# A change to a kernel

A Trainium2 kernel in Tile. Each change is traced through the code before it is run; then its result is given, and at the end why.

## The inputs

The reference program's inputs, by name, type and shape:

~~~text
x: float32 [1, 128, 256]
ctx_768: float32 [1, 12544, 192]
L0_xattn_Wq: float32 [256, 256]
L0_xattn_bq: float32 [256]
L0_xattn_Wk: float32 [192, 256]
L0_xattn_bk: float32 [256]
L0_xattn_Wv: float32 [192, 256]
L0_xattn_bv: float32 [256]
L0_xattn_W1: float32 [256, 512]
L0_xattn_b1: float32 [512]
L0_xattn_W2: float32 [512, 256]
L0_xattn_b2: float32 [256]
L0_attn_c_attn_w: float32 [256, 768]
L0_attn_c_attn_b: float32 [768]
L0_attn_c_proj_w: float32 [256, 256]
L0_attn_c_proj_b: float32 [256]
L0_ffn_Wg: float32 [256, 8]
L0_ffn_bg: float32 [8]
L0_ffn_W1: float32 [8, 256, 1024]
L0_ffn_b1: float32 [8, 1024]
L0_ffn_W2: float32 [8, 1024, 256]
L0_ffn_b2: float32 [8, 256]
L1_xattn_Wq: float32 [256, 1024]
L1_xattn_Wk: float32 [192, 1024]
L1_xattn_Wv: float32 [192, 1024]
L1_xattn_Wo: float32 [1024, 256]
L1_xattn_bo: float32 [256]
L1_attn_W: float32 [256, 256]
L1_ffn_router_kernel_DE: float32 [256, 8]
L1_ffn_kernel_gating_EDF: float32 [8, 256, 512]
L1_ffn_kernel_up_EDF: float32 [8, 256, 512]
L1_ffn_kernel_down_EFD: float32 [8, 512, 256]
~~~

## The kernel

This version passes the check below. Parts that the changes do not touch are left out, as marked.

~~~python
from contextlib import ExitStack, contextmanager
import concourse.bass as bass
import concourse.tile as tile
from concourse import mybir
from concourse.masks import make_identity
from concourse._compat import with_exitstack
F32 = mybir.dt.float32
AF = mybir.ActivationFunctionType
ALU = mybir.AluOpType
AX = mybir.AxisListType
P = 128
D = 256
C = 192
SK = 12544
NH = 16
NE = 8
KB = 512
SB = 1024
# ... lines 19 to 25 left out
def perceiver(ctx: ExitStack, tc: tile.TileContext, a: dict, out: bass.AP):
    nc = tc.nc
    const = ctx.enter_context(tc.tile_pool(name="const", bufs=1))
    ring = ctx.enter_context(tc.tile_pool(name="ring", bufs=RING))
    xp = ctx.enter_context(tc.tile_pool(name="xp", bufs=2))
    small = ctx.enter_context(tc.tile_pool(name="small", bufs=4))
    banks = {}
    @contextmanager
    def psum_pool(name, w):
        with tc.tile_pool(name=name, bufs=2, space=bass.MemoryType.PSUM) as pool:
            banks["pool"], banks["w"] = pool, w
            yield pool
    def ps_s(name):
        return banks["pool"].tile([P, 2, KB], F32, tag="s", name=name)
    def ps_w(name):
        return banks["pool"].tile([P, KB], F32, tag="w", name=name, bufs=banks["w"])
    def slot(name):
        return ring.tile([P, 2 * KB], F32, tag="p", name=name)
    def slot_weight(name, ap):
        k, n = ap.shape
# ... lines 46 to 48 left out
    ps_wide, ps_t, ps_mm = ps_s, ps_w, ps_w
    def weight(pool, name, ap, tag=None):
        k, n = ap.shape
# ... lines 52 to 54 left out
    def context_weight(pool, name, ap):
        n = ap.shape[1]
        lo = pool.tile([P, n], F32, tag=name + "_lo", name=name + "_lo")
        hi = pool.tile([P, n], F32, tag=name + "_hi", name=name + "_hi")
        nc.sync.dma_start(lo, ap[0:P, :])
        nc.sync.dma_start(hi[0:64, :], ap[P:C, :])
        nc.sync.dma_start(hi[64:P, :], ap[P:C, :])
        return lo, hi
# ... lines 63 to 77 left out
    for u in range(2):
        nc.vector.tensor_reduce(
            parity[:, u : u + 1], headmask.rearrange("p (i u) -> p u i", u=2)[:, u, :], AX.X, ALU.add
# ... lines 81 to 94 left out
    def add_row(ps, off, n, start=False, rows=rows):
        nc.tensor.matmul(ps, ones[0:1, :], rows[0:1, off : off + n], start=start, stop=True)
# ... lines 97 to 99 left out
    def layernorm(x, name, bank=None):
# ... lines 101 to 106 left out
        if bank is None:
            table(AF.Exp, name + "_table")
# ... lines 109 to 112 left out
        return xn, transposed(xp, xn, 2, name + "T", tag="xnT", bank=bank)
    def transposed(pool, t, n, name, tag, bank=None, **kw):
        tT = pool.tile([P, n, P], F32, tag=tag, name=name, **kw)
        for g in range(0, n, 4):
            m = min(4, n - g)
            pt = ps_t(f"{name}_ps{g}") if bank is None else bank
# ... lines 119 to 122 left out
    def residual(x, ps, name):
        y = xp.tile([P, D], F32, tag="x", name=name)
        nc.vector.tensor_tensor(y, ps, x, ALU.add)
        return y
    def normalised(pool, acc, hd, name):
# ... lines 128 to 130 left out
        nc.vector.tensor_tensor(
            o, acc[:, :, 0:hd], rden.unsqueeze(2).to_broadcast([P, NH, hd]), ALU.mult
        )
        return o.rearrange("p h d -> p (h d)")
    NS = (SK + SB - 1) // SB
    def load_context(pool, name, s, bufs, queue=None, place=None):
        k0 = s * SB
        n = min(SB, SK - k0)
        h = n // 2
        if place is None:
            lo = pool.tile([P, SB], F32, tag="ctx_lo", name=name + "_lo", bufs=bufs)
            hi = pool.tile([P, SB // 2], F32, tag="ctx_hi", name=name + "_hi", bufs=bufs)
        else:
            lo, hi = place(name + "_lo"), place(name + "_hi")
        queue = queue or nc.sync
        queue.dma_start(lo[:, :n], a["ctxT"][0:P, k0 : k0 + n])
        for r in range(2):
            queue.dma_start(
# ... lines 149 to 166 stand in the diff
        def tiled():
            for kc in range(h // P):
                ks = slice(kc * P, (kc + 1) * P)
# ... lines 170 to 183 stand in the diff
        m = src.shape[1]
        for i in range(m):
            nc.tensor.transpose(pt[:, i * P : (i + 1) * P], src[:, i, :], ident)
        return pt[:, : m * P].rearrange("p (m q) -> p m q", q=P)
    def spread_column(dst, col):
        nc.tensor.transpose(dst, col.to_broadcast([P, P]), ident)
    def evacuated(i, dst, src):
        if i:
            nc.scalar.copy(dst, src)
        else:
            nc.vector.tensor_copy(dst, src)
    def router(logits, name, then=None):
        nmax = small.tile([P, 1], F32, tag="r_nmax", name=name + "_nmax")
        nc.vector.tensor_reduce(nmax, logits, AX.X, ALU.max, negate=True)
        pr = small.tile([P, NE], F32, tag="r_e", name=name + "_e")
        nc.scalar.activation(pr, logits, AF.Exp, bias=nmax)
        tot = small.tile([P, 1], F32, tag="r_tot", name=name + "_tot")
        nc.vector.tensor_reduce(tot, pr, AX.X, ALU.add)
        rtot = small.tile([P, 1], F32, tag="r_rtot", name=name + "_rtot")
        nc.vector.reciprocal(rtot, tot)
        if then is not None:
# ... lines 205 to 208 left out
        for i in range(2):
            m = small.tile([P, 1], F32, tag=f"r_m{i}", name=f"{name}_m{i}")
            nc.vector.tensor_reduce(m, prob, AX.X, ALU.max)
            at = small.tile([P, NE], F32, tag=f"r_at{i}", name=f"{name}_at{i}")
            nc.vector.scalar_tensor_tensor(at, prob, m, rank, ALU.is_equal, ALU.mult)
            first = small.tile([P, 1], F32, tag=f"r_first{i}", name=f"{name}_first{i}")
            nc.vector.tensor_reduce(first, at, AX.X, ALU.max)
            oh = small.tile([P, NE], F32, tag=f"r_oh{i}", name=f"{name}_oh{i}")
            nc.vector.tensor_scalar(oh, at, first, None, ALU.is_equal)
            best.append((m, oh))
            if i == 0:
                rest = small.tile([P, NE], F32, tag="r_rest", name=name + "_rest")
                nc.vector.scalar_tensor_tensor(rest, oh, -2.0, prob, ALU.mult, ALU.add)
                prob = rest
        return best
    def combined(best, ws, scale, name):
# ... lines 225 to 227 left out
        nc.vector.scalar_tensor_tensor(w2, best[1][1], ws[1], w, ALU.mult, ALU.add)
# ... lines 229 to 231 left out
    with tc.tile_pool(name="l0w", bufs=1) as lw:
# ... lines 233 to 238 left out
        with tc.tile_pool(name="l0x", bufs=1) as work, ExitStack() as ps0:
            pp = ps0.enter_context(psum_pool("ps0", 2))
            AHEAD, LAG = 4, 13
            NV = 5
            sbs = [(j, s) for j in range(2) for s in range(NS)]
            groups = [(m, g) for m, (j, s) in enumerate(sbs) for g in range(min(SB, SK - s * SB) // 256)]
            per_octet = len(groups) // 2
            first = [t % per_octet % 10 == 0 for t in range(len(groups))]
            last = [t + 1 == len(groups) or first[t + 1] for t in range(len(groups))]
            range_of, start_of = [], []
            for t in range(len(groups)):
                if first[t]:
                    start_of.append(t)
                range_of.append(len(start_of) - 1)
            last_of = [t for t in range(len(groups)) if last[t]]
            kTs, ps, mx, spreads, kept, os, deferred = {}, {}, {}, {}, {}, {}, {}
# ... lines 255 to 265 left out
            def queries(j, xnT, pq):
# ... lines 267 to 271 left out
                nc.vector.tensor_scalar(
                    qT, pq[:, :P], cols[:, COL_BQ + j : COL_BQ + j + 1], 0.25, ALU.add, ALU.mult
# ... lines 274 to 276 left out
            def bank_m(name):
                return pp.tile([P, KB], F32, tag="m", name=name, bufs=1)
            def bank_o(name):
                return pp.tile([P, KB], F32, tag="o", name=name, bufs=1)
# ... lines 281 to 284 left out
            def pieces(t):
# ... lines 286 to 289 left out
                if g == 0:
                    ctxs[m] = load_context(work, f"x0_ctx{m}", s, 2, None if m else nc.scalar)
                    kTs[m] = work.tile([P, SB], F32, tag="kT", name=f"x0_kT{m}", bufs=3)
                lo, hi, h = ctxs[m]
# ... lines 294 to 296 left out
                filling = t < LAG - 1 + AHEAD
                def keys_out(r, src):
                    dst = kTs[m][:, r * h : (r + 1) * h]
                    if filling:
                        nc.scalar.activation(dst, src[:, :h], AF.Identity, bias=bias)
                    else:
                        nc.vector.tensor_scalar(dst, src[:, :h], bias, None, ALU.add)
# ... lines 304 to 307 left out
                def first_half(kind, make, w, evacuate):
                    bank = spare if kind == "v" and m < 2 else None
                    unit = make(f"x0_{kind}{m}", w, ctxs[m], j, bank)
                    tiled, whole, out = work_of[kind]
                    tiled.append(unit[1])
                    whole.append(lambda: unit[2](0))
                    out.append(lambda: evacuate(0, unit[0][0]))
                    deferred[m, kind] = lambda: unit[2](1), lambda: evacuate(1, unit[0][1])
                def second_half(kind):
                    for part, f in zip(work_of[kind][1:], deferred.pop((m, kind))):
                        part.append(f)
                short = s == NS - 1
                if g == 0:
                    first_half("k", project_keys, xwk, keys_out)
                if g == 1 or short:
                    second_half("k")
                if g == 2 or short:
                    first_half("v", project_values, xwv, values_out)
# ... lines 326 to 328 left out
            def scores(t):
                m, g = groups[t]
                st = [ps_s(f"x0_s{t}_{k}") for k in range(2)]
                for c in range(2):
                    ks = slice((2 * g + c) * P, (2 * g + c + 1) * P)
                    for i in range(4):
                        rs = slice(32 * i, 32 * i + 32)
                        nc.tensor.matmul(
                            st[i // 2][:, i % 2, 256 * c : 256 * c + 256], kTs[m][rs, ks],
                            qz[rs, sbs[m][0]].rearrange("p u q -> p (u q)"), start=True, stop=True,
                        )
                return st
            def keep(t, st):
                b = range_of[t]
                ps[t] = [slot(f"x0_p{t}_{k}") for k in range(2)]
                if t == start_of[b] + 1:
                    mx[b] = work.tile([P, 2, 2, KB], F32, tag="mx", name=f"x0_mx{b}")
                for k in range(2):
                    nc.scalar.copy(ps[t][k], st[k].rearrange("p a n -> p (a n)"))
                    if first[t]:
                        continue
                    m = mx[b][:, 1 - k]
                    old = ps[t - 1][1 - k].rearrange("p (a n) -> p a n", a=2) if t == start_of[b] + 1 else m
                    if b:
                        nc.vector.tensor_tensor(m, st[1 - k], old, ALU.max)
                if b == 0 and not first[t]:
                    for k in range(2):
                        m = mx[b][:, k]
                        new, old = (ps[i][k].rearrange("p (a n) -> p a n", a=2) for i in (t, t - 1))
                        nc.vector.tensor_tensor(m, new, old if t == 1 else m, ALU.max)
            def fold(b):
                spreads[b] = work.tile([P, 4, 256], F32, tag="spread", name=f"x0_spread{b}", bufs=2)
                for k in (1, 0):
                    dst, m = spreads[b][:, 2 * k : 2 * k + 2], mx[b][:, k].rearrange("p a (c n) -> p a c n", c=2)
                    if last_of[b] - start_of[b] < 9:
                        nc.vector.tensor_reduce(dst, m.rearrange("p a c n -> p a n c"), AX.X, ALU.max)
                    else:
                        nc.vector.tensor_tensor(dst, m[:, :, 0], m[:, :, 1], ALU.max)
            def range_maximum(b):
                for k in (1, 0):
                    free = last_of[b] + 1 - LAG + 2 >= start_of[b] - 1
# ... lines 370 to 395 left out
            def shift(engine, t, k, banks, by):
                if banks.stop > banks.start:
                    v = ps[t][k].rearrange("p (a c n) -> p a c n", a=2, c=2)[:, banks]
                    n = banks.stop - banks.start
                    engine.tensor_tensor(v, v, by[:, banks].unsqueeze(2).to_broadcast([P, n, 2, 256]), ALU.add)
# ... lines 401 to 406 left out
            def exponent(t, k):
                nc.scalar.activation(ps[t][k], ps[t][k], AF.Exp)
            def attend(t):
                m, g = groups[t]
                b = range_of[t]
                if first[t]:
                    os[b] = bank_o(f"x0_o{b}")
                p = ps.pop(t)
                v = vs[m % NV]
                for c in range(2):
                    for u in range(2):
                        for i in range(4):
                            n0 = KB * (i % 2) + 256 * c + P * u
                            nc.tensor.matmul(
                                os[b][32 * i : 32 * i + 32, u * P : (u + 1) * P],
                                v[:, 2 * g + c, 17 * (2 * i + u) : 17 * (2 * i + u) + 32],
                                p[i // 2][:, n0 : n0 + P],
                                start=(first[t] and c == 0 and u == 0), stop=(last[t] and c == 1),
                                skip_group_check=True,
                            )
# ... lines 427 to 452 left out
            with tc.manual_schedule():
                tiled, whole, k_out = pieces(0)
# ... lines 455 to 457 left out
                _, xnT = layernorm(x, "ln0", early[:, 0])
# ... lines 459 to 462 left out
                for t in range(len(groups) + LAG + 1):
# ... lines 464 to 469 left out
                    spread = range_spread(b) if b is not None else None
# ... lines 471 to 485 left out
                    ahead = [f for n in behind(t) for f in pieces(n)]
# ... lines 487 to 512 left out
            with tc.manual_schedule():
                xw1 = slot_weight("xw1", a["L0_xattn_W1"])
                xw2 = slot_weight("xw2", a["L0_xattn_W2"])
                pb = ps_mm("bvb_ps")
# ... lines 517 to 521 left out
                firstk, pairs = {}, {}
                def load_pair(n):
                    hi = slot(f"k0_hi{n}")
                    for s in range(n, min(n + 2, NS)):
                        k0, h = s * SB, min(SB, SK - s * SB) // 2
                        lo = slot(f"k0_lo{s}")
# ... lines 528 to 534 left out
                def first_keys():
                    for s in range(NS):
                        h = pairs[s][2]
                        pk, tiled, whole = project_keys(f"k0_{s}", kw, pairs[s], 0)
# ... lines 539 to 592 left out
                _, xnT = layernorm(x, "ln1")
        def expert_weights(e):
            return (
                [slot_weight(f"f0_w1_{e}_{c}", a["L0_ffn_W1"][e, c * P : (c + 1) * P]) for c in range(2)],
                [slot_weight(f"f0_w2_{e}_{c}", a["L0_ffn_W2"][e, c * 512 : (c + 1) * 512]) for c in range(2)],
            )
        experts = {}
        with tc.tile_pool(name="l0a", bufs=1) as work, tc.manual_schedule():
# ... lines 601 to 605 left out
            for j in (0, 2, 1, 3):
# ... lines 607 to 612 left out
                if j < 2:
                    qT = work.tile([P, P], F32, tag="qT", name=f"a0_qT{j}", bufs=2)
                    nc.vector.tensor_scalar(qT, pq[:, :P], b, 0.25, ALU.add, ALU.mult)
# ... lines 616 to 619 left out
            pv = ps_mm("a0_pv")
            for c in range(2):
                nc.tensor.matmul(pv[:, :D], xnT[:, c, :], caw[c][:, 0, 2 * D : 3 * D], start=(c == 0), stop=False)
            add_row(pv[:, :D], ROW_AV, D)
# ... lines 624 to 628 left out
            for g in range(2):
                for u in range(2):
                    for i in range(4):
                        rs = slice(32 * i, 32 * i + 32)
                        nc.tensor.matmul(
                            st[i // 2][:, i % 2, 2 * g + u, :], qz[rs, g, u, :], kT[rs, g, :], start=True, stop=True
                        )
            ps = []
            fill(1)
            for k in range(2):
                sm = work.tile([P, 8, P], F32, tag="sm", name=f"a0_sm{k}", bufs=2)
                nc.vector.tensor_tensor(
                    sm, st[k].rearrange("p a b n -> p (a b) n"), causal.unsqueeze(1).to_broadcast([P, 8, P]), ALU.add
# ... lines 642 to 644 left out
                p = work.tile([P, 8, P], F32, tag="ap", name=f"a0_p{k}", bufs=2)
                for e in range(8):
                    nc.scalar.activation(p[:, e], sm[:, e], AF.Exp, bias=nmax[:, e : e + 1])
                ps.append(p)
# ... lines 649 to 651 left out
            nc.vector.tensor_copy(v[:, :, 0:16], pv[:, :D].rearrange("p (h d) -> p h d", d=16))
            fill(4)
            load_pair(8)
            for g in range(2):
                pT = transposed(
                    work, ps[g].rearrange("p e n -> p (e n)"), 8, f"a0_pT{g}", tag="apT", bufs=2
# ... lines 658 to 679 left out
    lw = ctx.enter_context(tc.tile_pool(name="l1w", bufs=1))
# ... lines 681 to 685 left out
    with tc.tile_pool(name="l0f", bufs=2) as work, tc.manual_schedule():
        experts[2] = expert_weights(2)
        _, xnT = layernorm(x, "ln2")
# ... lines 689 to 702 left out
        def between(e, st):
            hb = work.tile([P, 8, P], F32, tag="hb", name=f"f0_hb{e}")
            b1 = cols[:, COL_B1 + 8 * e : COL_B1 + 8 * e + 8]
            nc.vector.tensor_tensor(hb, st, b1.unsqueeze(2).to_broadcast([P, 8, P]), ALU.add)
# ... lines 707 to 718 left out
        nc.vector.tensor_scalar(den, best[0][0], best[1][0], 1e-6, ALU.add, ALU.add)
# ... lines 720 to 722 left out
        hT = between(0, st)
        for e in range(NE):
            if e + 1 < NE:
                st = up(e + 1)
                nextT = between(e + 1, st)
# ... lines 728 to 735 left out
            if e == 0:
                pb = ps_mm("f0_pb")
                nc.tensor.matmul(pb[:, :D], weT, b2, start=True, stop=True)
                x = residual(x, pb[:, :D], "x3_b")
            if e + 3 < NE:
                experts[e + 3] = expert_weights(e + 3)
            elif e == NE - 1:
# ... lines 743 to 745 left out
            nc.vector.scalar_tensor_tensor(y, py[:, :D], we[:, e : e + 1], x, ALU.mult, ALU.add)
            x = y
            hT = nextT
    with tc.tile_pool(name="l1x", bufs=1) as work:
        ywk = context_weight(work, "ywk", a["L1_xattn_Wk"])
        ywv = context_weight(work, "ywv", a["L1_xattn_Wv"])
        PASSES, LAG = NH // 2, NS + 1
        periods = [(j, s) for j in range(PASSES) for s in range(NS)]
        NP = len(periods)
        ctxs, kTs, vs, ps, mx, sums, spreads, os = {}, {}, {}, {}, {}, {}, {}, {}
        folded, negm, final, ywo = {}, {}, {}, []
        qT = work.tile([P, 8, P], F32, name="x1_qT")
        with tc.manual_schedule():
            ywq = [slot_weight(f"ywq{c}", a["L1_xattn_Wq"][c * P : (c + 1) * P]) for c in range(2)]
            fill(2)
            _, xnT = layernorm(x, "ln3")
            fill(1)
            def queries(j0, j1):
                pq = ps_mm(f"x1_pq{j0}")
                for j in range(j0, j1):
                    for c in range(2):
                        nc.tensor.matmul(
                            pq[:, (j - j0) * P : (j - j0 + 1) * P], ywq[c][:, 0, j * P : (j + 1) * P],
                            xnT[:, c, :], start=(c == 0), stop=(c == 1),
                        )
                nc.vector.tensor_scalar(
                    qT[:, j0:j1, :].rearrange("p j n -> p (j n)"), pq[:, : (j1 - j0) * P], 0.125, None, ALU.mult
                )
            queries(0, 1)
        oT = work.tile([P, 8, P], F32, name="x1_oT")
        def tiles_of(s):
            n = min(SB, SK - s * SB) // P
            return [(0, 4), (4, 4)] if n == 8 else [(0, n)]
# ... lines 779 to 790 stand in the diff
                    nc.scalar.copy(dst, pk[r][:, :h])
# ... lines 792 to 803 stand in the diff
                )
            return tiled, whole, out
        def scores(t):
            j, s = periods[t]
            sts = []
            for i, (c0, n) in enumerate(tiles_of(s)):
                st = ps_s(f"x1_s{t}_{i}")
                for c in range(n):
                    ks = slice((c0 + c) * P, (c0 + c + 1) * P)
                    for u in range(2):
                        rs = slice(64 * u, 64 * u + 64)
                        nc.tensor.matmul(
                            st[:, u, c * P : (c + 1) * P], kTs[t][rs, ks], qT[rs, j, :], start=True, stop=True
                        )
                sts.append(st[:, :, : n * P])
# ... lines 819 to 825 stand in the diff
                mx[j] = work.tile([P, 2, KB], F32, tag="mx", name=f"x1_mx{j}")
            def copy(i):
                nc.scalar.copy(scores_kept(ps[t][i], sts[i].shape[2] // P), sts[i])
            def maximum(i):
                n = sts[i].shape[2] // P
                if s == 0 and i == 0:
# ... lines 832 to 846 stand in the diff
                between()
            if len(sts) == 2:
                maximum(1)
                copy(1)
            maximum(0)
        def fold(j):
            folded[j] = work.tile([P, 2, P], F32, tag="folded", name=f"x1_folded{j}")
            nc.vector.tensor_reduce(folded[j], mx[j].rearrange("p a (c q) -> p a q c", q=P), AX.X, ALU.max)
        def pass_maximum(j):
            pt = turned(ps_w(f"x1_mt{j}"), folded[j])
            negm[j] = small.tile([P, 2], F32, tag="negm", name=f"x1_negm{j}")
            nc.vector.tensor_reduce(negm[j], pt, AX.X, ALU.max, negate=True)
        def pass_spread(j):
            spreads[j] = work.tile([P, 2, P], F32, tag="spread", name=f"x1_spread{j}", bufs=2)
            if j == PASSES - 1:
# ... lines 862 to 885 stand in the diff
            o = final["both"][:, 0] if whole else ps_w(f"x1_o{t}")
            total = sum(n for c0, n in tiles_of(s))
            for p, (c0, n) in zip(ps[t], tiles_of(s)):
                for c in range(n):
                    for u in range(2):
                        us = slice(64 * u, 64 * u + 64)
                        n0 = KB * u + c * P
                        nc.tensor.matmul(
                            o[us, 0:P], vs[t][:, c0 + c, us], p[:, n0 : n0 + P],
                            start=(c0 + c == 0 and (s == 0 or not whole)),
                            stop=(c0 + c == total - 1 and (s == NS - 1 or not whole)), skip_group_check=True,
                        )
            return o
# ... lines 899 to 905 stand in the diff
                total = final["sums"]
                if s == NS - 1:
                    return
                if s == 0 and i == 0:
                    nc.vector.tensor_copy(total, scores_kept(p, n))
                    return
                if (s, i) == (NS - 2, len(tiles) - 1):
                    sums[j] = work.tile([P, 2, KB], F32, tag="wide", name="x1_allsums")
                nc.vector.tensor_tensor(sums.get(j, total), scores_kept(p, n), total, ALU.add)
                return
            v = p.rearrange("p (a c q) -> p a q c", a=2, q=P)[:, :, :, :n]
            part = work.tile([P, 2, P], F32, tag="part", name=f"x1_part{t}_{i}", bufs=3)
            nc.vector.tensor_reduce(part, v, AX.X, ALU.add)
# ... lines 919 to 925 stand in the diff
            j, s = periods[t]
            if j == PASSES - 1:
                return
            if s == 0:
                os[j] = work.tile([P, P], F32, tag="o", name=f"x1_oacc{j}", bufs=2)
                nc.vector.tensor_copy(os[j], o[:, 0:P])
            else:
                nc.vector.tensor_tensor(os[j], o[:, 0:P], os[j], ALU.add)
        def pass_end(j):
            pd = ps_w(f"x1_den{j}")
            parts = [(sums[j], c) for c in range(sums[j].shape[2] // P)]
            if j == PASSES - 1:
                n = tiles_of(NS - 1)[0][1]
                parts += [(scores_kept(ps[NP - 1][0], n), c) for c in range(n)]
            for i, (part, c) in enumerate(parts):
                for u in range(2):
                    nc.tensor.matmul(
                        pd[64 * u : 64 * u + 64, 0:P], ones[:, 0:64], part[:, u, c * P : (c + 1) * P],
                        start=(i == 0), stop=(i == len(parts) - 1), skip_group_check=True,
                    )
            if j < PASSES - 1:
                nc.vector.reciprocal(pd[:, 0:P], pd[:, 0:P])
                nc.vector.tensor_tensor(oT[:, j, :], os[j], pd[:, 0:P], ALU.mult)
            else:
                os[j] = work.tile([P, P], F32, tag="o", name=f"x1_rden{j}", bufs=2)
                nc.vector.reciprocal(os[j], pd[:, 0:P])
        def projected(j0, j1):
            for j in range(j0, j1):
# ... lines 954 to 961 stand in the diff
                if before == NP - 1:
                    pass_end(PASSES - 1)
                o = attend(before) if 0 <= before else None
                if 0 < t <= NP and periods[t - 1][1] == NS - 1:
                    pass_spread(periods[t - 1][0])
                if t == NP + 1:
                    context(t)
                    ywo.extend(
                        slot_weight(f"ywo{i}", a["L1_xattn_Wo"][512 * i : 512 * i + 512]) for i in range(2)
                    )
                if t == NP + 3:
                    for c in range(2):
                        nc.tensor.matmul(
                            final["both"][:, 1, D : 2 * D], ones, awT[:, c, :], start=(c == 0), stop=(c == 1)
                        )
                    projected(0, PASSES - 1)
                if t != NP + 1 and (NS <= t + 1 < NP or 0 <= e + 1 < NP):
                    context(t)
                k = keys(t + 1) if NS <= t + 1 < NP else None
                if t < NS:
                    kTs[t] = firstk[t]
                v = values(e + 1) if 0 <= e + 1 < NP else None
                sts = scores(t) if live else None
# ... lines 985 to 988 left out
                if 0 <= e < NP and periods[e][1] == 0:
                    shifted(e)
                if 0 <= e + 1 < NP and periods[e + 1][1]:
                    shifted(e + 1)
                late = 0 <= e < NP and periods[e][1] < 2
                if 0 <= e < NP and not late:
                    exponents(e)
                    if e == NP - 1:
                        table(AF.Sqrt, "ln4_table0")
                if o is not None:
                    added(before, 0)
                    if not end:
                        added(before, 1)
                    attended(before, o)
                short = k and v and periods[t + 1][1] == NS - 1
# ... lines 1004 to 1011 left out
                if live:
                    keep(t, sts, evicted if short else None)
                if t < NS:
# ... lines 1015 to 1017 left out
                if end:
                    fold(periods[t][0])
                if late:
                    exponents(e)
                if short:
                    k[2](0)
                elif k and v:
# ... lines 1025 to 1028 left out
                final_v = v and t == NP - 1
# ... lines 1030 to 1033 left out
                if end:
                    pass_maximum(periods[t][0])
                if o is not None:
                    if end:
                        added(before, 1)
                    del ps[before]
# ... lines 1040 to 1044 left out
                if 0 < before and periods[before - 1][1] == NS - 1:
                    pass_end(periods[before - 1][0])
            nc.vector.tensor_tensor(oT[:, PASSES - 1, :], final["both"][:, 0, 0:P], os[PASSES - 1], ALU.mult)
            projected(PASSES - 1, PASSES)
            py = final["both"][:, 1]
            add_row(py[:, :D], ROW_BO, D)
            x = residual(x, py[:, :D], "x4")
            wsum = final["both"][:, 1, D : 2 * D]
    with tc.tile_pool(name="l1a", bufs=1) as work, tc.manual_schedule():
        xn, xnT = layernorm(x, "ln4")
        ps = ps_mm("a1_ps")
        for c in range(2):
            nc.tensor.matmul(ps[:, :P], xnT[:, c, :], xnT[:, c, :], start=(c == 0), stop=(c == 1))
        nmax = small.tile([P, 1], F32, tag="s_nmax", name="a1_nmax")
        nc.vector.tensor_reduce(nmax, ps[:, :P], AX.X, ALU.max, negate=True)
# ... lines 1060 to 1062 left out
        nc.scalar.activation(ex, ps[:, :P], AF.Exp, bias=nb, scale=1.0 / 16.0)
        table(AF.Sqrt, "ln5_table0")
        tot = small.tile([P, 1], F32, tag="s_tot", name="a1_tot")
        nc.vector.tensor_reduce(tot, ex, AX.X, ALU.add)
# ... lines 1067 to 1073 left out
        nc.vector.tensor_reduce(vs, vac, AX.X, ALU.add)
# ... lines 1075 to 1077 left out
        nc.vector.tensor_reduce(ss, sp, AX.X, ALU.add)
        ss1 = small.tile([P, 1], F32, tag="s_ss1", name="a1_ss1")
        nc.vector.tensor_scalar(ss1, ss, 1e-9, None, ALU.add)
        rs = small.tile([P, 1], F32, tag="s_rs", name="a1_rs")
        nc.vector.reciprocal(rs, ss1)
        spn = work.tile([P, P], F32, name="a1_spn")
        nc.vector.tensor_scalar(spn, sp, rs, None, ALU.mult)
# ... lines 1085 to 1091 left out
        nc.vector.scalar_tensor_tensor(y, wsum, vs1, x, ALU.mult, ALU.add)
        x = y
    with tc.tile_pool(name="l1f", bufs=2) as work, tc.manual_schedule():
        _, xnT = layernorm(x, "ln5")
# ... lines 1096 to 1125 left out
        nc.scalar.activation(e2, dif, AF.Exp)
        table(AF.Silu, "f1_table")
        den = small.tile([P, 1], F32, tag="den", name="f1_den")
        nc.vector.tensor_scalar(den, e2, 1.0, None, ALU.add)
# ... lines 1130 to 1133 left out
        for e in range(NE):
# ... lines 1135 to 1143 left out
            nc.vector.scalar_tensor_tensor(y, py[:, :D], we[:, e : e + 1], x, ALU.mult, ALU.add)
# ... lines 1145 to 1189 left out
~~~

## The check

Each version is built for the chip and then run in the instruction-level simulator with its race detector on. The run must end, and the outputs must be finite and agree with the reference within bounds. A version can fail by a data race, a semaphore race, a deadlock, NaN or inf, wrong values, a read of memory that it has not written, or a refusal by the build. The simulator fills memory that was never written with NaN and refuses most reads of bytes that still belong to an earlier tile. Tile gives a tile its slot at its first write; tiles of one tag take their slots in the order in which the code first writes them, while other ready work may be reordered; a deadlock over slots is found when the kernel is built. The race detector takes semaphore waits and drains, with what follows from them, as order. Queue order serves between TensorE's matmuls and transposes, except in the row-tile case below; on another engine it does not order a compute instruction's write after an earlier compute instruction's read, whatever the distance. It also counts as data races, when nothing orders them, two engines on one PSUM bank and 32-partition quadrant, reads included; two matmuls from different row tiles of one tiling mode into one bank and quadrant; and two Pool instructions in which different Q7 cores both read or both write the same 16 partitions, the cores being counted from each operand's start partition. A wait on an engine's compute instruction covers its earlier compute instructions. Most reads of SBUF or PSUM bytes last written under another tensor's name are refused, padding included.

## Change 1, to the kernel above

~~~diff
--- before.py
+++ after.py
@@ -149,18 +149,18 @@
                 hi[64 * r : 64 * r + 64, :h], a["ctxT"][P:C, k0 + r * h : k0 + (r + 1) * h]
             )
         return lo, hi, h
-    def project_keys(name, wk, cx, j, bank=None):
+    def project_keys(name, wk, cx, j, bank=None, ahead=True):
         lo, hi, h = cx
         ps = [(bank or ps_w)(f"{name}_{r}") for r in range(2)]
         js = slice(j * P, (j + 1) * P)
         def tiled():
             for r in range(2):
                 rs = slice(64 * r, 64 * r + 64)
-                nc.tensor.matmul(ps[r][:, :h], wk[1][rs, js], hi[rs, :h], start=True, stop=False)
+                nc.tensor.matmul(ps[r][:, :h], wk[1][rs, js], hi[rs, :h], start=ahead, stop=not ahead)
         def whole(r):
-            nc.tensor.matmul(ps[r][:, :h], wk[0][:, js], lo[:, r * h : (r + 1) * h], start=False, stop=True)
+            nc.tensor.matmul(ps[r][:, :h], wk[0][:, js], lo[:, r * h : (r + 1) * h], start=not ahead, stop=ahead)
         return ps, tiled, whole
-    def project_values(name, wv, cx, j, bank=None):
+    def project_values(name, wv, cx, j, bank=None, ahead=True):
         lo, hi, h = cx
         ps = [(bank or ps_w)(f"{name}_{r}") for r in range(2)]
         js = slice(j * P, (j + 1) * P)
@@ -170,14 +170,14 @@
                 for r in range(2):
                     rs = slice(64 * r, 64 * r + 64)
                     nc.tensor.matmul(
-                        ps[r][:, ks], hi[rs, ks], wv[1][rs, js], start=(kc == 0), stop=False,
+                        ps[r][:, ks], hi[rs, ks], wv[1][rs, js], start=(ahead and kc == 0), stop=not ahead,
                         skip_group_check=True,
                     )
         def whole(r):
             for kc in range(h // P):
                 nc.tensor.matmul(
                     ps[r][:, kc * P : (kc + 1) * P], lo[:, r * h + kc * P : r * h + (kc + 1) * P],
-                    wv[0][:, js], start=False, stop=True, skip_group_check=True,
+                    wv[0][:, js], start=(not ahead and kc == 0), stop=ahead, skip_group_check=True,
                 )
         return ps, tiled, whole
     def turned(pt, src):
@@ -779,12 +779,12 @@
         def context(t):
             place = slot if t >= NP and (t - NP) % 3 == 2 else None
             ctxs[t] = load_context(work, f"x1_ctx{t}", (t + 1) % NS, 2, place=place)
-        def keys(t):
+        def keys(t, ahead=True):
             j, s = periods[t]
             kTs[t] = work.tile([P, SB], F32, tag="kT", name=f"x1_kT{t}", bufs=2)
             cx = ctxs[t - 1]
             h = cx[2]
-            pk, tiled, whole = project_keys(f"x1_k{t}", ywk, cx, j)
+            pk, tiled, whole = project_keys(f"x1_k{t}", ywk, cx, j, ahead=ahead)
             def out(r):
                 dst = kTs[t][:, r * h : (r + 1) * h]
                 if r:
@@ -792,12 +792,12 @@
                 else:
                     nc.vector.tensor_copy(dst, pk[r][:, :h])
             return tiled, whole, out
-        def values(t):
+        def values(t, ahead=True):
             j, s = periods[t]
             vs[t] = work.tile([P, 8, P], F32, tag="v", name=f"x1_v{t}", bufs=3)
             cx = ctxs[t + LAG - 2]
             n = cx[2] // P
-            pv, tiled, whole = project_values(f"x1_v{t}", ywv, cx, j)
+            pv, tiled, whole = project_values(f"x1_v{t}", ywv, cx, j, ahead=ahead)
             def out(r):
                 nc.scalar.copy(
                     vs[t][:, r * n : (r + 1) * n, :].rearrange("p k d -> p (k d)"), pv[r][:, : n * P]
@@ -819,7 +819,7 @@
             return sts
         def scores_kept(p, n):
             return p.rearrange("p (a n) -> p a n", a=2)[:, :, : n * P]
-        def keep(t, sts, between=None):
+        def keeping(t, sts):
             j, s = periods[t]
             ps[t] = [slot(f"x1_p{t}_{i}") for i in range(len(sts))]
             if s == 0:
@@ -832,15 +832,19 @@
                     return
                 old = scores_kept(ps[t][0], 4) if s == 0 else mx[j][:, :, : n * P]
                 nc.vector.tensor_tensor(mx[j][:, :, : n * P], sts[i], old, ALU.max)
-            if j == 0:
-                for i in range(len(sts)):
-                    copy(i)
-                for i in range(len(sts)):
-                    if s or i:
-                        n = sts[i].shape[2] // P
-                        m = mx[j][:, :, : n * P]
-                        old = scores_kept(ps[t][0], 4) if s == 0 else m
-                        nc.vector.tensor_tensor(m, scores_kept(ps[t][i], n), old, ALU.max)
+            def first_maximum(i):
+                if s or i:
+                    n = sts[i].shape[2] // P
+                    m = mx[j][:, :, : n * P]
+                    old = scores_kept(ps[t][0], 4) if s == 0 else m
+                    nc.vector.tensor_tensor(m, scores_kept(ps[t][i], n), old, ALU.max)
+            return copy, maximum if j else first_maximum
+        def keep(t, sts, between=None):
+            copy, maximum = keeping(t, sts)
+            if periods[t][0] == 0:
+                for f in (copy, maximum):
+                    for i in range(len(sts)):
+                        f(i)
                 return
             copy(0)
             if between is not None:
@@ -862,24 +866,38 @@
                 final["sums"] = ps_s("x1_sums")
                 final["both"] = ps_s("x1_both")
             pb = ps_w(f"x1_mb{j}")
-            if j == PASSES - 1:
-                final["spread"] = pb
+            final["spread"] = pb
             for u in range(2):
                 spread_column(pb[:, u * P : (u + 1) * P], negm[j][:, u : u + 1])
             nc.scalar.copy(spreads[j].rearrange("p u q -> p (u q)"), pb[:, : 2 * P])
+        done = set()
+        def once(*what):
+            new = what not in done
+            done.add(what)
+            return new
+        def shift(t, i, beside=False):
+            j, s = periods[t]
+            tiles = tiles_of(s)
+            if i >= len(tiles) or not once("shift", t, i):
+                return
+            n = tiles[i][1]
+            v = ps[t][i].rearrange("p (a c q) -> p a c q", a=2, q=P)[:, :, :n, :]
+            engine, by = nc.gpsimd, spreads[j]
+            if beside:
+                engine, by = nc.vector, final["spread"][:, : 2 * P].rearrange("p (u q) -> p u q", q=P)
+            engine.tensor_tensor(v, v, by.unsqueeze(2).to_broadcast([P, 2, n, P]), ALU.add)
         def shifted(t):
             j, s = periods[t]
-            for i, (p, (c0, n)) in enumerate(zip(ps[t], tiles_of(s))):
-                v = p.rearrange("p (a c q) -> p a c q", a=2, q=P)[:, :, :n, :]
-                engine, by = nc.gpsimd, spreads[j]
-                if j == PASSES - 1 and (i == 0 or s == 0):
-                    engine, by = nc.vector, final["spread"][:, : 2 * P].rearrange("p (u q) -> p u q", q=P)
-                engine.tensor_tensor(v, v, by.unsqueeze(2).to_broadcast([P, 2, n, P]), ALU.add)
+            for i in range(2):
+                shift(t, i, j == PASSES - 1 and (i == 0 or s == 0))
+        def exponent(t, i):
+            tiles = tiles_of(periods[t][1])
+            if i < len(tiles) and once("exponent", t, i):
+                v = scores_kept(ps[t][i], tiles[i][1])
+                nc.scalar.activation(v, v, AF.Exp)
         def exponents(t):
-            j, s = periods[t]
-            for p, (c0, n) in zip(ps[t], tiles_of(s)):
-                v = scores_kept(p, n)
-                nc.scalar.activation(v, v, AF.Exp)
+            for i in range(2):
+                exponent(t, i)
         def attend(t):
             j, s = periods[t]
             whole = j == PASSES - 1
@@ -899,7 +917,7 @@
         def added(t, i):
             j, s = periods[t]
             tiles = tiles_of(s)
-            if i >= len(tiles):
+            if i >= len(tiles) or not once("added", t, i):
                 return
             p, n = ps[t][i], tiles[i][1]
             if j == PASSES - 1:
@@ -919,7 +937,7 @@
             if s == 0 and i == 0:
                 sums[j] = part
                 return
-            total = work.tile([P, 2, P], F32, tag="sums", name=f"x1_sums{t}_{i}", bufs=2)
+            total = work.tile([P, 2, P], F32, tag="sums", name=f"x1_sums{t}_{i}", bufs=3)
             nc.gpsimd.tensor_tensor(total, sums[j], part, ALU.add)
             sums[j] = total
         def attended(t, o):
@@ -954,8 +972,143 @@
                 nc.tensor.matmul(
                     final["both"][:, 1, :D], oT[:, j, :], ywo[j // 4][:, j % 4, :], start=(j == 0), stop=False
                 )
+        through = []
+        rest = []
+        def two_periods(t):
+            at = periods[t][1]
+            ends, ends_later, begins = at == NS - 1, at == NS - 2, at == 0
+            b = [t - LAG, t + 1 - LAG]
+            nx = [u + 2 for u in b]
+            j = periods[t][0] - begins
+            def first_part():
+                os_ = []
+                for u in b[: 1 if begins else 2]:
+                    if u >= 0:
+                        os_.append((u, attend(u)))
+                while through:
+                    pass_end(through.pop())
+                return os_
+            def taken(os_):
+                for u, o in os_:
+                    attended(u, o)
+                    del ps[u]
+                    if periods[u][1] == NS - 1:
+                        through.append(periods[u][0])
+            os_ = first_part()
+            context(t)
+            context(t + 1)
+            if not ends and not begins:
+                for u in nx[: 1 if ends_later else 2]:
+                    shifted(u)
+            kTs[t] = kTs.get(t) or firstk[t]
+            sts = scores(t)
+            k, v = keys(t + 1), values(t + 1 - NS)
+            k[0]()
+            v[0]()
+            if not begins:
+                while rest:
+                    added(*rest.pop(0))
+            taken(os_)
+            copy, maximum = keeping(t, sts)
+            copy(0)
+            two = len(sts) == 2
+            if begins or ends:
+                if begins:
+                    maximum(1)
+                    copy(1)
+                else:
+                    maximum(0)
+                    fold(j)
+                for f in k[1:]:
+                    for r in range(2):
+                        f(r)
+                pass_maximum(j)
+                v[1](0)
+                pass_spread(j)
+                v[1](1)
+                for r in range(2):
+                    v[2](r)
+                first, second = (b[1], nx) if begins else (nx[0], nx[1:])
+                shift(first, 0, True)
+                shift(first, 1)
+                for u in second:
+                    shifted(u)
+                while rest:
+                    added(*rest.pop(0))
+                exponents(first)
+                for i in range(2):
+                    added(first, i)
+                if begins:
+                    exponents(nx[0])
+                    added(nx[0], 0)
+            else:
+                for f in (k, v):
+                    for r in range(2):
+                        f[1](r)
+                if ends_later:
+                    k[2](1)
+                    for r in range(2):
+                        v[2](r)
+                maximum(1)
+                copy(1)
+                if ends_later:
+                    k[2](0)
+                    maximum(0)
+                    exponents(nx[0])
+                    for i in range(2):
+                        added(nx[0], i)
+                else:
+                    maximum(0)
+                    exponent(nx[0], 0)
+                    for r in range(2):
+                        k[2](r)
+                    exponent(nx[0], 1)
+                    for r in range(2):
+                        v[2](r)
+                    exponents(nx[1])
+                    for i in range(2):
+                        added(nx[0], i)
+                    added(nx[1], 0)
+            k, v = keys(t + 2, False), values(t + 2 - NS, False)
+            for f in (k, v):
+                for r in range(2):
+                    f[1](r)
+            if begins:
+                late = [(b[1], attend(b[1]))]
+            k[0]()
+            v[0]()
+            if ends:
+                exponent(nx[1], 0)
+            for r in range(2):
+                k[2](r)
+            for r in range(2):
+                v[2](r)
+            if begins:
+                taken(late)
+                added(nx[0], 1)
+            elif ends:
+                added(nx[1], 0)
+            elif not ends_later:
+                added(nx[1], 1)
+            sts = scores(t + 1)
+            copy, maximum = keeping(t + 1, sts)
+            copy(0)
+            if ends or begins:
+                exponents(nx[1])
+                rest.extend((nx[1], i) for i in range(2))
+            if len(sts) == 2:
+                maximum(1)
+                copy(1)
+            maximum(0)
+            if ends_later:
+                fold(j)
+        PAIRED = range(NS - 1, NP - 2)
         with tc.manual_schedule():
             for t in range(NP + LAG):
+                if t in PAIRED:
+                    if (t - PAIRED[0]) % 2 == 0:
+                        two_periods(t)
+                    continue
                 before, live = t - LAG, t < NP
                 e = before + 1
                 end = live and periods[t][1] == NS - 1
~~~

### Trace

1. Hunks in order.
 - `project_keys`, `project_values`: an `ahead` flag decides whether `tiled` or `whole` carries `start`. Two `ps_w` banks each.
 - `keys`, `values`: pass the flag on. Tags `kT` (2), `v` (3), `ctx_lo`/`ctx_hi` (2).
 - `keep` split into `keeping` plus a caller. Ring tag `p`, tag `mx`.
 - `pass_spread`: `final["spread"] = pb` in every pass. `once`, `shift`, `exponent` split per tile.
 - `added`: a `once` guard; tag `sums` grows from 2 to 3.
 - `two_periods` and the loop: t from 12 to 101 runs in pairs.

2. Constants. NS = 13, LAG = 14, PASSES = 8, NP = 104. `PAIRED = range(12, 102)` holds 90 values, so 45 pairs start at t = 12, 14, ..., 100. The first index s of a pair goes 12, 1, 3, 5, 7, 9, 11, 0, 2, 4, 6, 8, 10 and repeats. So `ends` holds at t = 12, 38, 64, 90, `ends_later` at 24, 50, 76, and `begins` at 26, 52, 78. Period s = 12 has n = 256, h = 128 and one score tile.

3. Do the accumulation flags still sum both halves? With `ahead=False`, `whole(r)` for keys writes all h columns with start True, and `tiled` then adds with start False. For values, kc = 0 clears the bank's bits. The Trainium skill's PSUM page says a matmul without the first flag overwrites where the bit is clear, so kc = 1..3 overwrite; their bits are then set and `tiled` adds. The two row tiles of `tiled` write `ps[0]` and `ps[1]`, different banks. Values are right.

4. Do indices agree? Pair t = 28: `keys(29)` reads `ctxs[28]`; `values(16)` reads `ctxs[28]`; `keys(30)` and `values(17)` read `ctxs[29]`. Both contexts are loaded at the top, after the previous pair's readers, in two slots. kT(30) takes the slot of kT(28), read by `scores(28)` earlier. The v slots: at t = 26, v13, v14 and v15 are live at most, with v12 already attended. These fit.

5. Pass ends. At t = 24 the second half runs `fold(0 + ...)` for `j = periods[24][0]` = 1, since t + 1 = 25 is s = 12 of pass 1. At t = 26, `j = 2 - 1 = 1`, and `first = 13`, s = 0 of pass 1, `nx = [14, 15]`. At t = 12, `first = 0` and `nx[1] = 1`. Each `shift` therefore meets the spread of its own pass. `shift(first, 0, True)` has one PSUM input and one SBUF input on VectorE, which is legal; ScalarE's copy of the same `pb` is on the same bank, and Tile orders a same-bank pair of two engines.

6. Does `sums` with 3 slots lock? At t = 26 the last total of pass 0, F, waits for `pass_end(0)`, issued in t = 28's `first_part`. Totals (13,1), (14,0) take the other two slots; (14,1) needs F's slot and holds GpSimd until TensorE reaches `pass_end(0)`. TensorE needs before that `attend(14)`, `attend(15)`, whose shifts were queued on GpSimd earlier. No cycle. The `once` guard skips the second `added(nx[1], 0)` at `ends`, and `rest` runs before `taken` deletes `ps`.

7. PSUM budget. `ps_s` tiles are [P, 2, 512] F32, two banks each, two slots: 4 banks. PSUM has 8 banks, so tag `w` can have at most 4 slots of one bank. The left-out line that sets w for this pool cannot raise that; the layer-0 pool shows 4 + 2 + 1 + 1 = 8.

8. Normal pair, t = 28, order of first writes in `w`: o14, o15, pd, k0, k1, v0, v1. With four slots some of k and v wait for `attended` and the reciprocal product of `pass_end`. Those are VectorE instructions that need only earlier TensorE work (`attend`, `pass_end`). No cycle. The second k', v' wait for `k[2]`, `v[2]`, on VectorE and ScalarE, which need the earlier `tiled` and `whole`. This closes.

9. `ends` pair, t = 38: mt and pb come after k whole and out, so mt takes a freed k slot, and v0, v1, mt, pb make four. Then k'0, k'1, v'0, v'1 replace them as the ScalarE and VectorE readers finish. TensorE next issues `k[0]()`, `v[0]()` with no new `w` tile. This closes too.

10. `begins` pair, t = 26, second half. The lines are:
 `k, v = keys(t + 2, False), values(t + 2 - NS, False)`
 `for f in (k, v): ... f[1](r)`
 `late = [(b[1], attend(b[1]))]`
 `k[0]()`, `v[0]()`.
 `f[1]` is `whole`, so the first writes go to k'0, k'1, v'0, v'1: four `w` slots. `attend(13)` is in pass 1, so `whole` is False there and `o = ps_w("x1_o13")` wants a fifth.

11. Can one of the four be free by then? Each is released after its last accessor, and the accessors of k' include the `tiled` matmuls of `k[0]()` and then `k[2](r)`, which read the sum. `k[0]()` and `v[0]()` stand on TensorE after `attend(13)`. So `attend(13)` waits for a release that needs `k[2]`, which needs `k[0]()`, which is queued behind `attend(13)`. The waiting `attend(13)` and the `k[0]()` that its release needs are both on TensorE, in that order, unlike step 8, where VectorE could go on.

12. Could the scheduler put `k[0]()` first? The block is under `tc.manual_schedule()`, whose body is not printed; the name says that the written order is kept on an engine. If ready work were pulled past the blocked `attend`, the cycle would dissolve. That is the remaining doubt. No earlier place in the printed code needs such a pull on TensorE.

13. Remaining places. Ring tag `p`: at t = 26 the live periods are 13 to 26 when `copy(0)` writes, no more than in the unpaired loop. `kTs.get(t) or firstk[t]` at t = 12 takes `firstk[12]`. Lines 1015 to 1017, skipped at t = 12, are left out.

14. Weighing: values, indices, contexts and totals hold. The late `attend` at t = 26 asks for a fifth `w` bank while four half-finished accumulations hold all that can exist, and their second halves follow it on the same queue. With the written order kept, this should be found as a deadlock over slots at build.

Verdict before the run: it deadlocks (chance of passing: 22 in 100).

### Result

The version deadlocked.

~~~text
DeadlockException: Deadlock detected!
Tile x1_o13_7440 (needed by I-7441, InstMatmult from kernel.py::911) is waiting for a slot of tag 'w' of pool 'ps1' (bufs=4); all of that tag's slots are held by x1_k28_0_7425, x1_k28_1_7426, x1_v15_0_7428, x1_v15_1_7429.
Tile x1_ctx29_hi_7548 (needed by I-7550, InstDMACopy from kernel.py::148) is waiting for a slot of tag 'ctx_hi' of pool 'l1x' (bufs=2); all of that tag's slots are held by x1_ctx27_hi_7335, x1_ctx28_hi_7543.
If the tiles on a line above must be live at the same time, raise bufs= for their tag or give some of them another tag.
  line 1339, in kernel: with tile.TileContext(nc) as tc:
~~~

## Trying a fix

Steps 10 and 11 found this fault: `x1_o13` is their fifth `w` tile, and `x1_k28_0`, `x1_k28_1`, `x1_v15_0`, `x1_v15_1` are the four holders. The `x1_ctx29_hi` line follows from it: the blocked `tiled` matmuls still have to read `x1_ctx27_hi`.

~~~diff
--- before.py
+++ after.py
@@ -1074,6 +1074,4 @@
                 for r in range(2):
                     f[1](r)
-            if begins:
-                late = [(b[1], attend(b[1]))]
             k[0]()
             v[0]()
@@ -1085,5 +1083,5 @@
                 v[2](r)
             if begins:
-                taken(late)
+                taken([(b[1], attend(b[1]))])
                 added(nx[0], 1)
             elif ends:
~~~

`attend(13)` now follows `k[0]()`, `v[0]()` and all four evacuations, so `x1_o13` can take the slot that `k[2](0)` frees. v13, v14 and v15 fill the three `v` slots until then, and period 13 still leaves the ring before `keeping(27, sts)` asks for slots. Faults may remain that the build never reached: values, races, or the left-out lines 1015 to 1017 skipped at t = 12. A pass is more likely than not. Chance of passing: 72 in 100.

The patched version passed the check.

The run confirms that the build finds no slot cycle now and that values and races pass in the simulator; the patched version was not run on a chip. It passes with lines 1015 to 1017 skipped at t = 12, though what those lines do is left out. The patch cures the fault. It gives up the change's placing of `attend(13)`, and its like in the other `begins` pairs, between the two halves.

## Why change 1 failed

A PSUM slot is released only after the last use of its tile, and TensorE takes its matmuls in the written order here. A tile that waits for a slot must therefore not stand in front of the matmuls on which every possible release rests. The rule comes from the code's order and the message.

Before the change, the printed loop wrote `o = attend(before)` ahead of `keys(t + 1)` and `values(e + 1)`, so no half-finished key or value sum of that round stood in front of it.

On a chip. The build stops while the instructions are being ordered, so no program exists and nothing reaches a chip.

The trace in hindsight. The forecast before the first run was right, for the right cause; steps 10 and 11 decided it.

Step 6 is false where it says "(14,1) needs F's slot". The total of (14,0) is the last reader of the total of (13,1), so that slot comes free. Three slots then hold F, the (14,0) total and the new one, and GpSimd need not wait for `pass_end(0)`. The finding did not rest on it.

The result settles step 12's doubt: ready work was not pulled past the blocked matmul. It also agrees with step 7's bound on tag `w`.

To carry over. When an accumulation is split so that other matmuls on the same queue stand between its halves, count the PSUM slots of the tag held by half-finished groups at each new tile between them, in the pass-boundary branches as well as the ordinary one.
